# A change to a kernel

A Trainium2 kernel in raw Bass. Each change is traced through the code before it is run; then its result is given, and at the end why.

## The inputs

The reference program's inputs, by name, type and shape:

~~~text
x: float32 [2, 1024, 256]
ctx_1024: float32 [2, 64, 256]
mask_BxSxS2_bk1: bool [2, 1024, 64]
L0_attn_w_q: float32 [16, 256, 64]
L0_attn_w_k: float32 [16, 256, 64]
L0_attn_w_v: float32 [16, 256, 64]
L0_attn_w_o: float32 [1024, 256]
L0_xattn_W_kv: float32 [256, 512]
L0_xattn_b_kv: float32 [512]
L0_xattn_W_q: float32 [256, 256]
L0_xattn_b_q: float32 [256]
L0_xattn_W1: float32 [256, 1024]
L0_xattn_b1: float32 [1024]
L0_xattn_W2: float32 [1024, 256]
L0_xattn_b2: float32 [256]
L0_ffn_Wr: float32 [256, 8]
L0_ffn_br: float32 [8]
L0_ffn_W1: float32 [8, 256, 1024]
L0_ffn_b1: float32 [8, 1024]
L0_ffn_W2: float32 [8, 1024, 256]
L0_ffn_b2: float32 [8, 256]
L1_attn_W_qkv: float32 [256, 768]
L1_attn_b_qkv: float32 [768]
L1_attn_W_proj: float32 [256, 256]
L1_attn_b_proj: float32 [256]
L1_xattn_wq: float32 [256, 256]
L1_xattn_wk: float32 [256, 256]
L1_xattn_wv: float32 [256, 256]
L1_xattn_wo: float32 [256, 256]
L1_ffn_clip_x: float32 [1]
L1_ffn_clip_down: float32 [1]
L1_ffn_w_gate: float32 [704, 256]
L1_ffn_w_up: float32 [704, 256]
L1_ffn_w_down: float32 [256, 704]
~~~

## The kernel

This version passes the check below. Parts that the changes do not touch are left out, as marked.

~~~python
from contextlib import ExitStack
import concourse.bass as bass
from concourse import mybir
F32 = mybir.dt.float32
FR = mybir.dt.float32r
BF = mybir.dt.bfloat16
U8 = mybir.dt.uint8
I32 = mybir.dt.int32
ALU = mybir.AluOpType
ACT = mybir.ActivationFunctionType
AX = mybir.AxisListType
B, S, D, T = 2, 1024, 256, 2048
NT = T // 128
EPS = 1e-5
MAGIC = 12582912.0
# ... lines 16 to 24 stand in the diff
              "f_hpr f_sm f_par f_s1 f_res f_hp dve").split()
class Count:
    def __init__(self, sem):
        self.sem, self.n = sem, 0
    def up(self):
        self.n += 1
        return self.n
def pump(steps, n):
    for _ in range(n):
        while steps:
            try:
                next(steps[0])
                break
            except StopIteration:
                steps.pop(0)
class Work:
    def __init__(self):
        self.parts, self.left = [], 0
    def add(self, steps, n):
# ... lines 44 to 52 left out
def program(nc, A, out):
    ctx = ExitStack()
    with ctx:
        s = {n: ctx.enter_context(nc.semaphore(n)) for n in SEMAPHORES}
        def sb(c, name, shape, dt=F32):
            return c.enter_context(nc.sbuf_tensor(name, shape, dt))
        PS = ctx.enter_context(nc.psum_tensor("PS", [128, 8, 512], F32))
        def mm(e, o, l, r, start, stop, shared=False):
            return e.matmul(o, l, r, start=start, stop=stop, skip_group_check=shared)
        def mm3(e, o, l, r, first, last, shared=False):
            (lh, ll), (rh, rl) = l, r
            mm(e, o, lh, rh, first, False, shared)
            mm(e, o, ll, rh, False, False, shared)
            return mm(e, o, lh, rl, False, last, shared)
        kp = "(k p) n -> p k n"
        ident = sb(ctx, "ident", [128, 128])
        X = sb(ctx, "X", [128, NT, D])
        cols = sb(ctx, "cols", [128, A["cols"].shape[1]])
        st_s = sb(ctx, "st_s", [128, NT, 6])
        st_a = sb(ctx, "st_a", [128, NT, 2])
# ... lines 73 to 93 stand in the diff
        c.close()
        rows = sb(ctx, "rows", [128, 5, D])
        ones = sb(ctx, "ones", [128, 128])
        xh, xl = sb(ctx, "xh", [128, 2, T], FR), sb(ctx, "xl", [128, 2, T], FR)
# ... lines 98 to 101 left out
        V1 = sb(ctx, "s_V", [128, 8, 16, 32])
# ... lines 103 to 107 left out
        c_aT = sb(cm, "c_aT", [128, T])
        m_wr = sb(cm, "m_wr", [128, 2, 8])
        m_wrh, m_wrl = sb(cm, "m_wrh", [128, 2, 8], FR), sb(cm, "m_wrl", [128, 2, 8], FR)
        m_b2 = sb(cm, "m_b2", [8, D])
# ... lines 112 to 131 stand in the diff
        f_w = [sb(ctx, f"f_w{i}", [128, 6, D]) for i in range(2)]
        f_ws = sb(ctx, "f_ws", [128, 3, 14])
# ... lines 134 to 185 left out
        def norm_steps(e, own, tiles, waits):
# ... lines 187 to 234 left out
        R = [slice(0, 64), slice(64, 128)]
        ROW = [slice(64, 65), slice(0, 1)]
        N_G = 128
# ... lines 238 to 241 left out
        Y_B = ((7, 6, 3, 2), (2, 3, 4, 5))
# ... lines 243 to 245 left out
        def pe_l0(e):
            def turned(b):
                for i in range(4):
                    j0 = 8 * b + 2 * i
# ... lines 250 to 298 left out
            def totals(n, half, bk):
                e.wait_ge(s["a_add"], 14 * (n + 1))
                for a in range(2):
                    t = mm(e, PS[64 * a:64 * a + 64, bk, :], a_one[:, :],
                           a_sum[2 * (n % 2) + a][:, half * 512:half * 512 + 512], True, True)
                t.then_inc(s["a_dn"], 1)
            def first_pair(n, b):
# ... lines 306 to 329 stand in the diff
            first_pair(0, 0)
            for b in range(B):
                n0, m = 8 * b, 0
                for v in range(32):
                    q, j, js = v // 8, v % 8, slice((v % 8) * 128, (v % 8 + 1) * 128)
# ... lines 335 to 344 left out
                    t.then_inc(s["a_vp"], 1)
                    if m < 16 and (v >= 10 and v % 5 < 4 if b else v % 3 != 1):
                        natural(n0, m)
                        m += 1
# ... lines 349 to 355 stand in the diff
                    a, k = t // 8, t % 8
                    if x == 0:
                        e.wait_ge(s["a_ve"], 32 * (b + 1))
                        e.wait_ge(s["a_zero"], 12)
# ... lines 360 to 365 left out
                    ks, ms = slice(k * 128, (k + 1) * 128), list(maxima_at(t)) if nxt else []
# ... lines 367 to 393 left out
                for f in range(N_G * (b + 1) - 4, N_G * (b + 1) - 2):
                    weigh(f)
                weigh(N_G * (b + 1) - 2)
# ... lines 397 to 402 stand in the diff
                    totals(n0 + 7, half, half)
                if b == 0:
# ... lines 405 to 411 stand in the diff
                    e.wait_ge(s["t_tr"], 4 * b + i + 1)
                    e.activation(a_xh[:, :, i * 256:i * 256 + 256], PS[:, 4 + i % 2, :].rearrange("p (k n) -> p k n", k=2),
                                 ACT.Copy).then_inc(s["t_xh"], 1)
            def proj(n, u, bk):
                i, cs = n % 2, slice((u % 2) * 512, (u % 2) * 512 + 512)
                e.wait_ge(s["a_pj"], 4 * n + u + 1)
                for a in range(2):
                    if u < 2:
                        ins = e.activation(KH[i][a][R[a], cs], PS[R[a], bk, :], ACT.Copy)
                    else:
                        ins = e.activation(QS[i][a][R[a], cs], PS[R[a], bk, :], ACT.Copy, scale=0.125)
                ins.then_inc(s["a_qk"], 1)
            def query(n, a):
# ... lines 425 to 443 left out
            for b in range(B):
# ... lines 445 to 453 left out
                for x in range(N_G):
# ... lines 455 to 472 left out
                    if nxt and t in (8, 12):
                        query(n + 1, t // 12)
                    if nxt and t == 14:
                        max_rows(n + 1)
                emptied(16 * b + 15)
# ... lines 478 to 483 stand in the diff
                    h = a_xh[:, :, i * 256:i * 256 + 256]
                    e.wait_ge(s["t_xh"], 4 * b + i + 1)
                    e.tensor_tensor(a_xl[:, :, i * 256:i * 256 + 256], PS[:, 4 + i % 2, :].rearrange("p (k n) -> p k n", k=2),
                                    h.bitcast(F32), ALU.subtract).then_inc(s["t_xl"], 1)
            def low(n, u, bk):
                i, cs = n % 2, slice((u % 2) * 512, (u % 2) * 512 + 512)
                e.wait_ge(s["a_qk"], 4 * n + u + 1)
                for a in range(2):
                    if u < 2:
                        ins = e.tensor_tensor(KL[i][a][R[a], cs], PS[R[a], bk, :], KH[i][a][R[a], cs].bitcast(F32),
                                              ALU.subtract)
                    else:
                        ins = e.scalar_tensor_tensor(QS[i][a][R[1 - a], cs], PS[R[a], bk, :], 0.125,
# ... lines 497 to 509 left out
            def inverse(n, half, bk):
                for c in range(2):
                    r = PS[:, bk, c * 256:c * 256 + 256]
                    e.wait_ge(s["a_dn"], 2 * n + half + 1)
                    e.reciprocal(r, r).then_inc(own.sem, 1)
                    t = own.up()
                    yield
                z = a_Z[:, n % 8, half * 512:half * 512 + 512]
                e.wait_ge(own.sem, t)
# ... lines 519 to 532 stand in the diff
            e.wait_ge(s["a_wp"], 1)
            e.tensor_tensor(a_wl[:, :], a_wr[:, :], a_wh[:, :].bitcast(F32), ALU.subtract).then_inc(s["a_wp"], 1)
            turned(0)
            first_pair(0)
            for b in range(B):
                n0 = 8 * b
# ... lines 539 to 545 stand in the diff
                    for u in ((0, 1), (2,), (3,))[t] if nxt and t < 3 else ():
                        low(n + 1, u, U_B[u])
                    ms = list(maxima_at(t)) if nxt else []
                    for m in ms[:2]:
# ... lines 550 to 552 left out
                    if x >= 16 and t in (8, 9, 13, 14):
                        pump([quotient], 2 if t in (8, 13) else 1)
                    for m in ms[2:]:
                        maximum(n + 1, m)
# ... lines 557 to 565 stand in the diff
                    hi, lo = VW[q][:, 0:512], VW[q][:, 512:1024]
                    if q == 0:
                        e.wait_ge(s["a_vr"], 64 * (b + 1))
                    if b and q == 0:
                        e.wait_ge(s["a_s"], 2 * N_G)
                    e.tensor_copy(hi, a_wv[:, q, :]).then_inc(s["a_vw"], 1)
                    e.wait_ge(s["a_vw"], 2 * (4 * b + q) + 1)
                    e.tensor_tensor(lo, a_wv[:, q, :], hi.bitcast(F32), ALU.subtract).then_inc(s["a_vw"], 1)
# ... lines 574 to 609 left out
        def sp_l0(e):
            def tokens(g):
# ... lines 612 to 625 left out
            for n in range(16):
# ... lines 627 to 639 left out
                for a in range(2):
                    e.dma_start(QM[i][a][ROW[a], :].bitcast(F32),
                                a_mh[8 * a:8 * a + 8, i, :].bitcast(F32)).then_inc(s[f"row{i}"], 16)
                if n == 7:
                    e.wait_ge(s["a_pv"], N_G)
                    e.wait_ge(s["a_add"], 112)
# ... lines 646 to 651 stand in the diff
        last_of = {x: 8 * (1 + max(i for i, jb in enumerate(jobs) if jb[0] == x)) for x in range(-1, 8)}
# ... lines 653 to 665 left out
        for g in range(4):
# ... lines 667 to 669 left out
            at(n + 2, "gated bias", g, 1)
        for x in range(-1, 6):
            at(last_of[x] + LAG, "weights", x)
# ... lines 673 to 679 stand in the diff
                    who = "m_gT" if what[0] == "gates turned" else "m_b7"
                    count[who] += 1
                    b7_free[what] = before
                    before = b7[what] = (who, count[who])
# ... lines 684 to 752 stand in the diff
                    ex, g = jobs[jb]
                    W, cs, fs = Ws[(ex + 1) % 2], slice(g * 512, g * 512 + 512), slice(f * 128, f * 128 + 128)
                    if f == 0:
                        e.wait_ge(s["m_w2"], 2 * (ex + 2))
# ... lines 757 to 766 left out
                    t.then_inc(s["m_a"], 1)
                m = n - LAG
                if 0 <= m < N_SEQ:
                    jb, f = divmod(m, N_F)
# ... lines 771 to 776 stand in the diff
                        o = PS[:, 2 * (jb % 2) + q // 2, (q % 2) * 256:(q % 2) * 256 + 256]
                        l = slice(q * 128, q * 128 + 128)
# ... lines 779 to 784 stand in the diff
                    who, v = b7_free[what]
                    e.wait_ge(s[who], v)
                    if what[0] == "turn":
                        _, turn, g, half = what
# ... lines 789 to 806 left out
                    else:
                        _, g, half = what
                        who, v = b7["gates turned", g]
                        e.wait_ge(s[who], v)
                        e.wait_ge(s["c_l2"], 32)
                        for q in range(2):
                            j = 4 * g + 2 * half + q
                            t = mm(e, PS[:, 7, q * 256:(q + 1) * 256], gT[:, j * 128:(j + 1) * 128], m_b2[:, :], True, True)
# ... lines 815 to 845 stand in the diff
                    ex, r = jobs[jb][0], n % R_M
                    func, bcol = (ACT.Gelu, C_B1 + f) if ex < 0 else (ACT.Relu, C_MB1 + 8 * ex + f)
                    e.wait_ge(s["m_a"], n + 1)
                    if n >= R_M:
                        e.wait_ge(s["m_y"], n - R_M + 1)
                    e.activation(m_gh[r][:, :], PS[:, 4 + n % 3, :], func, bias=cols[:, bcol:bcol + 1]).then_inc(s["m_gh"], 1)
# ... lines 852 to 857 stand in the diff
                        e.wait_ge(s["m_p7"], b7_pe[what])
                        e.activation(xh[:, :, j * 128:(j + 2) * 128], PS[:, 7, :].rearrange("p (k n) -> p k n", k=2),
                                     ACT.Copy).then_inc(s["m_h7"], 1)
                    elif what[0] == "gates turned":
                        e.wait_ge(s["m_p7"], b7_pe[what])
# ... lines 863 to 865 left out
        def gate_steps(e, own, h):
            js = slice(8 * h, 8 * h + 8)
# ... lines 868 to 939 left out
            e.tensor_tensor(gt, dd, bc(GG), ALU.mult).then_inc(own.sem, 1)
            t = own.up()
            yield
            e.wait_ge(own.sem, t)
# ... lines 944 to 986 stand in the diff
                e.wait_ge(s["m_y"], 8 * jb + 8)
                for q in range(4):
                    j = 4 * g + q
                    ps = PS[:, 2 * (jb % 2) + q // 2, (q % 2) * 256:(q % 2) * 256 + 256]
                    if ex < 0:
                        e.wait_ge(s["c_xb"], j + 1)
                        e.tensor_tensor(X[:, j, :], ps, X[:, j, :], ALU.add).then_inc(s["m_fin"], 1)
# ... lines 994 to 1000 left out
            for n in range(max(plan) + 1):
# ... lines 1002 to 1004 left out
                    e.tensor_tensor(m_gl[r][:, :], m_g0[r][:, :], m_gh[r][:, :].bitcast(F32), ALU.subtract).then_inc(s["m_gl"], 1)
                m = n - LAG
                if 0 <= m < N_SEQ:
# ... lines 1008 to 1011 left out
                    if f == N_F - 1:
# ... lines 1013 to 1018 stand in the diff
                        slow.add(norm_steps(e, own, tiles, {j: xat[j] for j in tiles}), 25)
                    elif what[0] == "turn":
                        j = 4 * what[2] + 2 * what[3]
                        h = xh[:, :, j * 128:(j + 2) * 128]
                        e.wait_ge(s["m_h7"], turns[what])
# ... lines 1024 to 1041 left out
                for i in range(10 if slow.left else 7 if 0 in gated else 9):
                    if slow.left:
                        slow.step()
                    if gates.left and (i % 2 == 0 or not slow.left):
                        gates.step()
# ... lines 1047 to 1059 stand in the diff
                e.tensor_tensor(W["w1l"][:, :, :], raw1[:, :, :], W["w1h"][:, :, :].bitcast(F32),
                                ALU.subtract).then_inc(s["m_w1"], 1)
                e.wait_ge(s["m_r2"], 16 * (k + 1))
                e.tensor_copy(W["w2h"][:, :, :], raw2[:, :, :]).then_inc(s["m_w2"], 1)
                e.wait_ge(s["m_w2"], 2 * k + 1)
# ... lines 1065 to 1070 left out
                e.tensor_tensor(X[:, j, :], X[:, j, :], rows[:, 1, :], ALU.add).then_inc(s["c_xb"], 1)
            split(1)
            for n in sorted(plan):
                for what in plan[n]:
                    if what[0] == "weights":
                        split(what[1] + 3)
                    elif what[0] == "prepare":
                        e.wait_ge(s["m_y"], last_of[-1])
                        for i, (hi, lo) in enumerate(((s_vh, s_vl), (s_wh, s_wl))):
                            e.wait_ge(s["s_wrl"], 16 * (i + 1))
                            e.tensor_copy(hi[:, :], s_wr[:, :]).then_inc(s["s_w"], 1)
                            e.wait_ge(s["s_w"], 2 * i + 1)
# ... lines 1083 to 1095 stand in the diff
                    e.wait_ge(s["m_w1"], 2 * k)
                e.dma_start(raw1[:, :, :], w1.rearrange(kp, p=128)).then_inc(s["m_r1"], 16)
                if k:
                    e.wait_ge(s["m_w2"], 2 * k)
                e.dma_start(raw2[:, :, :], w2.rearrange(kp, p=128)).then_inc(s["m_r2"], 16)
# ... lines 1101 to 1146 left out
        count = {"s_b7": 0, "s_nr": 0, "t_xl": 16, "x_ql": 0}
        for what in order:
# ... lines 1149 to 1163 left out
        def turned(e, i, bk):
# ... lines 1165 to 1169 left out
        def project(e, j0, bk):
            for i in range(2):
                b, j = divmod(j0 + i, 8)
                for g in range(2):
                    t = mm(e, PS[:, bk, i * 256:i * 256 + 256], Zs[b][:, g, j * 128:(j + 1) * 128], s_wp[:, g, :], g == 0, g == 1)
            return t
        def query(e, g, m, bk):
            cs, ms = slice(g * 512, g * 512 + 512), slice(m * 128, m * 128 + 128)
# ... lines 1178 to 1513 left out
                    e.tensor_copy(s_wh[:, :], s_wr[:, :]).then_inc(s["s_w"], 1)
                    e.wait_ge(s["s_w"], 2 * g + 3)
                    e.tensor_tensor(s_wl[:, :], s_wr[:, :], s_wh[:, :].bitcast(F32), ALU.subtract).then_inc(s["s_w"], 1)
# ... lines 1517 to 2081 left out
    bq, bk = i["L1_attn_b_qkv"][0:256], i["L1_attn_b_qkv"][256:512]
# ... lines 2083 to 2124 left out
~~~

## The check

Each version is built for the chip and then run in the instruction-level simulator with its race detector on. The run must end, and the outputs must be finite and agree with the reference within bounds. A version can fail by a data race, a semaphore race, a deadlock, NaN or inf, wrong values, a read of memory that it has not written, or a refusal by the build. The simulator fills memory that was never written with NaN and refuses most reads of bytes that still belong to an earlier tile.

## Change 1, to the kernel above

~~~diff
--- before.py
+++ after.py
@@ -16,9 +16,9 @@
 IR = [128] * 5 + [64]
 C_BK, C_BQ, C_B1, C_MB1, C_LQ, C_LK = 0, 2, 4, 12, 76, 80
 SEMAPHORES = ("normed io0 io1 io2 io3 t_xl a_max t_tr a_wp a_pj a_low a_cp a_mhd a_nz a_n a_rw a_exp a_z a_pv a_add a_dn "
-              "a_wo a_ve a_yd a_y ident a_vw a_vp a_zero row0 row1 a_s t_xh a_qk a_wr a_vr cols c_l1 c_kv c_wqs c_qe c_q "
-              "c_kT c_sub c_s c_E c_e0 c_aT c_vd c_et c_ol c_o m_w2 m_g0 m_a m_gl m_fin m_y m_gate c_l2 m_p7 c_exp c_oh "
-              "m_gh m_h7 m_gT c_l0 rows c_xb m_b7 m_r1 m_w1 m_r2 s_wrl s_w s_z1 s_wpl s_g0 s_g1 s_g2 s_g3 s_n s_exp s_i "
+              "a_y a_wo a_ve a_yd c_kT c_qe c_vd ident a_vw a_vp a_zero row0 row1 a_s t_xh a_qk a_wr rows c_kv a_vr cols "
+              "c_l1 c_l0 c_l2 c_wqs c_q c_s c_sub c_exp c_E c_e0 c_et c_aT c_o c_oh c_ol m_fin m_w2 m_g0 m_a m_gl m_y "
+              "m_gate m_p7 m_gh m_h7 m_gT c_xb m_b7 m_r1 m_w1 m_r2 s_wrl s_w s_z1 s_wpl s_g0 s_g1 s_g2 s_g3 s_n s_exp s_i "
               "s_st s_b7 s_za s_pv s_red x_lk x_lv x_pl s_zm s_p7 s_ip x_qh s_hi s_zd0 s_zd1 s_mhd f_l0 f_l1 f_iv f_qv "
               "x_ql s_nr s_xb x_lq x_lh x_K0 x_K1 x_lm f_qp x_fp x_ev x_z x_lo x_zT x_o x_n0 x_n1 x_t x_min x_s x_q x_ft "
               "x_sub x_ex x_res f_max x_rcp x_mx f_dv f_sp f_xr f_xq f_xt f_h f_gu f_hq f_y f_yp f_cl f_e4 f_sil f_up f_hr "
@@ -73,21 +73,22 @@
         st_r = sb(ctx, "st_r", [128, 5, NT])
         c = ExitStack()
         a_V = sb(c, "a_V", [128, 8, 1024])
-        a_Z = sb(c, "a_Z", [128, 8, S])
         QS = [[sb(c, f"a_QS{i}{j}", [128, S], FR) for j in range(2)] for i in range(2)]
         KH = [[sb(c, f"a_KH{i}{j}", [128, S], FR) for j in range(2)] for i in range(2)]
         QM = [[sb(c, f"a_QM{i}{j}", [128, S], FR) for j in range(2)] for i in range(2)]
         KL = [[sb(c, f"a_KL{i}{j}", [128, S], FR) for j in range(2)] for i in range(2)]
+        a_sum = [sb(c, f"a_sum{i}", [128, S]) for i in range(4)]
+        a_one = sb(c, "a_one", [128, 64])
+        a_nm = sb(c, "a_nm", [128, 2, 16])
+        a_mh = sb(c, "a_mh", [16, 2, 128], FR)
+        sb(c, "a_gap", [128, 32])
+        a_Z = sb(c, "a_Z", [128, 8, S])
         N_P = 5
         a_P = sb(c, "a_P", [128, N_P, S])
         a_wo = a_P[:, 3:5, :].rearrange("p a (c n) -> p (a c) n", n=D)
         a_wv = a_P[:, 0:2, :].rearrange("p a (c n) -> p (a c) n", n=512)
-        a_sum = [sb(c, f"a_sum{i}", [128, S]) for i in range(4)]
         a_wr = sb(c, "a_wr", [128, 512])
         a_wh, a_wl = sb(c, "a_wh", [128, 512], FR), sb(c, "a_wl", [128, 512], FR)
-        a_one = sb(c, "a_one", [128, 64])
-        a_nm = sb(c, "a_nm", [128, 2, 16])
-        a_mh = sb(c, "a_mh", [16, 2, 128], FR)
         with ExitStack() as c1:
             a_xh, a_xl = sb(c1, "a_xh", [128, 2, S], FR), sb(c1, "a_xl", [128, 2, S], FR)
         a_wo1 = sb(c, "a_wo1", [128, 8, D])
@@ -112,20 +113,21 @@
         m_L, m_D, m_G = (sb(cm, f"m_{x}", [128, NT, 8]) for x in ("L", "D", "G"))
         m_sc = sb(cm, "m_sc", [128, 8, NT])
         c = ExitStack()
-        c_wq, c_wqh, c_wql = sb(c, "c_wq", [128, 2, D]), sb(c, "c_wqh", [128, 2, D], FR), sb(c, "c_wql", [128, 2, D], FR)
+        c_wq = sb(c, "c_wq", [128, 2, D])
         c_wkv = sb(c, "c_wkv", [128, 2, 512])
         c_ct = sb(c, "c_ct", [128, 2, 128])
-        c_kT = sb(c, "c_kT", [128, 2, 128])
-        c_v = sb(c, "c_v", [128, D])
-        c_qT = sb(c, "c_qT", [128, 2, T])
-        c_sm = sb(c, "c_sm", [128, 3, NT])
         c_E = V1[:, 0:4, :, :].rearrange("p a h n -> p (a h n)").rearrange("p (j n) -> p j n", n=128)
+        c_qT = V1[:, 4:8, :, :].rearrange("p a h n -> p (a h n)").rearrange("p (k n) -> p k n", k=2)
         c.close()
         c = ExitStack()
         R_M, N_F, LAG = 4, 8, 2
         m_g0 = [sb(c, f"m_g{i}", [128, 512]) for i in range(R_M)]
         m_gh = [sb(c, f"m_gh{i}", [128, 512], FR) for i in range(R_M)]
         m_gl = [sb(c, f"m_gl{i}", [128, 512], FR) for i in range(R_M)]
+        c_wqh, c_wql = sb(c, "c_wqh", [128, 2, D], FR), sb(c, "c_wql", [128, 2, D], FR)
+        c_kT = sb(c, "c_kT", [128, 2, 128])
+        c_v = sb(c, "c_v", [128, D])
+        c_sm = sb(c, "c_sm", [128, 3, NT])
         gT = c_aT[0:8, :]
         c.close()
         cm.close()
@@ -306,24 +308,45 @@
                 e.wait_ge(s["a_z"], 32 * b)
                 for u, bk in enumerate(F_B):
                     proj(n, u, bk)
-            def project(b):
-                e.wait_ge(s["a_wo"], 16 * (b + 1))
-                if b == 0:
-                    e.wait_ge(s["a_ve"], 64)
-                else:
-                    e.wait_ge(s["a_exp"], 4 * N_G)
-                    e.wait_ge(s["a_z"], 64)
-                wo = (a_wo, a_wo1)[b]
-                for j0 in (0, 4):
-                    for ps in (range(7), (7,)):
-                        e.wait_ge(s["a_nz"], 16 * b + (14 if len(ps) > 1 else 15 + j0 // 4))
-                        for j in range(j0, j0 + 4):
-                            if j >= 4 and len(ps) > 1:
-                                e.wait_ge(s["a_yd"], 8 * b + j - 3)
-                            for p in ps:
-                                t = mm(e, PS[:, Y_B[b][j % 4], 0:256], a_Z[:, p, j * 128:(j + 1) * 128], wo[:, p, :], p == 0, p == 7)
-                            if p == 7:
-                                t.then_inc(s["a_y"], 1)
+            def out_tile(b, j, ps):
+                for p in ps:
+                    t = mm(e, PS[:, Y_B[b][j % 4], 0:256], a_Z[:, p, j * 128:(j + 1) * 128], (a_wo, a_wo1)[b][:, p, :],
+                           p == 0, p == 7)
+                if p == 7:
+                    t.then_inc(s["a_y"], 1)
+            def project_first():
+                e.wait_ge(s["a_wo"], 16)
+                e.wait_ge(s["a_ve"], 64)
+                e.wait_ge(s["a_nz"], 16)
+                for j in range(8):
+                    if j >= 4:
+                        e.wait_ge(s["a_yd"], j - 3)
+                    out_tile(0, j, range(8))
+            def project_last():
+                e.wait_ge(s["a_wo"], 32)
+                e.wait_ge(s["a_z"], 64)
+                e.wait_ge(s["t_xl"], 12)
+                e.wait_ge(s["a_nz"], 30)
+                for j in range(4):
+                    out_tile(1, j, range(7))
+                context_keys(e)
+                e.wait_ge(s["a_nz"], 31)
+                for j in range(4):
+                    out_tile(1, j, (7,))
+                e.wait_ge(s["a_nz"], 32)
+                for j in range(4, 8):
+                    e.wait_ge(s["a_yd"], 8 + j - 3)
+                    out_tile(1, j, range(8))
+                    if j == 4:
+                        for i, bk in enumerate((0, 1, 6, 0)):
+                            if i == 2:
+                                e.wait_ge(s["c_kT"], 1)
+                            if i == 3:
+                                e.wait_ge(s["c_qe"], 1)
+                            context_query(e, i // 2, i % 2, bk)
+                    if j == 5:
+                        e.wait_ge(s["c_vd"], 1)
+                        context_scores(e, 0, 7)
             e.wait_ge(s["ident"], 16)
             turned(0)
             e.wait_ge(s["t_xl"], 4)
@@ -349,7 +372,7 @@
                     if v == 25 + 5 * b:
                         rows_turned(n0)
                 if b:
-                    project(0)
+                    project_first()
                 for x in range(N_G):
                     g, n, t = N_G * b + x, n0 + x // 16, x % 16
                     nxt = n + 1 < n0 + 8
@@ -397,6 +420,12 @@
                 weigh(N_G * (b + 1) - 1)
                 if b == 0:
                     turned(1)
+                else:
+                    e.wait_ge(s["normed"], 8)
+                    for i in range(4):
+                        if i >= 2:
+                            e.wait_ge(s["t_xl"], 8 + i - 1)
+                        context_tokens(e, i, 4 + i % 2)
                 e.wait_ge(s["a_max"], N_G * (b + 1))
                 e.wait_ge(s["a_mhd"], n0 + 8)
                 for half in range(2):
@@ -405,7 +434,7 @@
                     e.wait_ge(s["t_xl"], 8)
                     e.wait_ge(s["a_nz"], 14)
                     first_pair(8, 1)
-            project(1)
+            project_last()
         def act_l0(e):
             def turned(b):
                 for i in range(4):
@@ -478,6 +507,8 @@
                 if b == 0:
                     turned(1)
                     first_pair(8)
+            for i in range(4):
+                context_tokens_high(e, i, 4 + i % 2)
         def dve_l0(e, own):
             def turned(b):
                 for i in range(4):
@@ -519,14 +550,12 @@
                 e.wait_ge(s["a_z"], 4 * n + 4)
                 e.tensor_tensor(z, z, PS[:, bk, :], ALU.mult).then_inc(s["a_nz"], 1)
                 yield
-            def project(b):
-                for jj in range(8 * b, 8 * b + 8):
-                    e.wait_ge(s["a_y"], jj + 1)
-                    e.scalar_tensor_tensor(X[:, jj, :], X[:, jj, :], 2.0, PS[:, Y_B[b][jj % 4], 0:256],
-                                           ALU.mult, ALU.add).then_inc(s["a_yd"], 1)
-                    if jj % 4 == 3:
-                        pump([norm_steps(e, own, list(range(jj - 3, jj + 1)),
-                                         {i: (s["a_yd"], i + 1) for i in range(jj - 3, jj + 1)})], 99)
+            def out_tile(b, jj):
+                e.wait_ge(s["a_y"], jj + 1)
+                e.scalar_tensor_tensor(X[:, jj, :], X[:, jj, :], 2.0, PS[:, Y_B[b][jj % 4], 0:256],
+                                       ALU.mult, ALU.add).then_inc(s["a_yd"], 1)
+            def norm(j0):
+                return norm_steps(e, own, list(range(j0, j0 + 4)), {i: (s["a_yd"], i + 1) for i in range(j0, j0 + 4)})
             e.memset(a_one[:, :], 1.0)
             e.wait_ge(s["a_wr"], 16)
             e.tensor_copy(a_wh[:, :], a_wr[:, :]).then_inc(s["a_wp"], 1)
@@ -539,7 +568,10 @@
                 for m in range(16):
                     maximum(n0, m)
                 if b:
-                    project(0)
+                    for j in range(8):
+                        out_tile(0, j)
+                        if j % 4 == 3:
+                            pump([norm(j - 3)], 99)
                 for x in range(N_G):
                     n, t = n0 + x // 16, x % 16
                     nxt = n + 1 < n0 + 8
@@ -557,9 +589,27 @@
                 if b == 0:
                     turned(1)
                     first_pair(8)
+                else:
+                    for i in range(4):
+                        context_tokens_low(e, i, 4 + i % 2)
                 for half in range(2):
                     pump([inverse(n0 + 7, half, half)], 3)
-            project(1)
+            e.wait_ge(s["rows"], 16)
+            e.wait_ge(s["c_kv"], 2)
+            e.tensor_tensor(c_v[:, :], PS[:, 7, 0:256], rows[:, 0, :], ALU.add).then_inc(s["c_vd"], 1)
+            for j in range(8, 12):
+                out_tile(1, j)
+            pump([norm(8)], 99)
+            softmax = context_softmax(e, own, 0, 7)
+            for j in range(12, 16):
+                out_tile(1, j)
+                if j in (13, 14):
+                    pump([softmax], 2 if j == 13 else 3)
+            slow = [norm(12)]
+            for g in range(2):
+                for m in range(2):
+                    pump(slow, 7)
+                    context_out_low(e, g, m, 2 + m)
         def pool_l0(e):
             def value_weights(b):
                 for q in range(4):
@@ -646,6 +696,14 @@
                     e.dma_start(a_wo[:, :, :], A["w_o"].rearrange("(c p) n -> p c n", p=128)).then_inc(s["a_wo"], 16)
             e.wait_ge(s["a_pj"], 64)
             e.dma_start(a_wo1[:, :, :], A["w_o"].rearrange("(c p) n -> p c n", p=128)).then_inc(s["a_wo"], 16)
+            e.wait_ge(s["a_pv"], 2 * N_G)
+            e.wait_ge(s["a_add"], 224)
+            e.dma_start(c_wkv[:, :, :], A["c_wkv"].rearrange(kp, p=128)).then_inc(s["c_l1"], 16)
+            e.dma_start(c_ct[:, :, :], A["ctxT"].rearrange(kp, p=128)).then_inc(s["c_l1"], 16)
+            e.dma_start(c_wq[:, :, :], A["c_wq"].rearrange(kp, p=128)).then_inc(s["c_l0"], 16)
+            e.dma_start(rows[:, :, :], A["rows"].partition_broadcast(128)).then_inc(s["rows"], 16)
+            e.dma_start(m_wr[:, :, :], A["m_wr"].rearrange(kp, p=128)).then_inc(s["c_l2"], 16)
+            e.dma_start(m_b2[:, :], A["m_b2"]).then_inc(s["c_l2"], 16)
         jobs = [(-1, g) for g in range(4)]
         jobs += [(x, g) for gg in ((0, 1), (2, 3)) for x in (0, 1) for g in gg]
         jobs += [(x, g) for x in range(2, 8) for g in range(4)]
@@ -673,7 +731,7 @@
         at(8 * 30, "prepare")
         N_SEQ = 8 * len(jobs)
         b7, b7_free, turns = {}, {}, {}
-        count, before = {"m_b7": 0, "m_gT": 0}, ("c_sub", 2)
+        count, before = {"m_b7": 0, "m_gT": 0}, ("c_ol", 8)
         for n in sorted(plan):
             for what in plan[n]:
                 if what[0] in ("turn", "logits", "gates turned", "gated bias"):
@@ -684,69 +742,138 @@
                     if what[0] == "turn":
                         turns[what] = len(turns) + 1
         b7_pe = {what: i + 1 for i, what in enumerate(b7)}
-        def pe_rest(e):
-            e.wait_ge(s["normed"], 16)
-            for i in range(8):
-                if i >= 2:
-                    e.wait_ge(s["t_xl"], 8 + i - 1)
-                for j in range(2):
-                    for k in range(2):
-                        t = e.transpose(PS[:, 6 + i % 2, k * 256 + j * 128:k * 256 + (j + 1) * 128],
-                                        X[:, 2 * i + j, k * 128:(k + 1) * 128], ident[:, :])
-                t.then_inc(s["t_tr"], 1)
+        EARLY = {0: [("tokens", 4, 7), ("tokens", 5, 2)], 1: [("tokens", 6, 3), ("tokens", 7, 7)],
+                 2: [("query", 2, 0, 2), ("query", 2, 1, 3)], 3: [("query", 3, 0, 7), ("query", 3, 1, 2)],
+                 5: [("scores", 1, 3)], 8: [("turned", 2, 7)], 9: [("out", 2, 0, 7)], 10: [("out", 2, 1, 7)],
+                 11: [("turned", 3, 0)], 12: [("out", 3, 0, 1), ("out", 3, 1, 7)]}
+        def context_tokens(e, i, bk):
+            e.wait_ge(s["normed"], 2 * i + 2)
+            for j in range(2):
+                for k in range(2):
+                    t = e.transpose(PS[:, bk, k * 256 + j * 128:k * 256 + (j + 1) * 128],
+                                    X[:, 2 * i + j, k * 128:(k + 1) * 128], ident[:, :])
+            t.then_inc(s["t_tr"], 1)
+        def context_tokens_high(e, i, bk):
+            e.wait_ge(s["t_tr"], 8 + i + 1)
+            e.activation(xh[:, :, i * 256:i * 256 + 256], PS[:, bk, :].rearrange("p (k n) -> p k n", k=2),
+                         ACT.Copy).then_inc(s["t_xh"], 1)
+        def context_tokens_low(e, i, bk):
+            h = xh[:, :, i * 256:i * 256 + 256]
+            e.wait_ge(s["t_xh"], 8 + i + 1)
+            e.tensor_tensor(xl[:, :, i * 256:i * 256 + 256], PS[:, bk, :].rearrange("p (k n) -> p k n", k=2),
+                            h.bitcast(F32), ALU.subtract).then_inc(s["t_xl"], 1)
+        def context_keys(e):
             e.wait_ge(s["c_l1"], 32)
             for m in range(2):
                 for k in range(2):
-                    t = mm(e, PS[:, 0, m * 128:(m + 1) * 128], c_wkv[:, k, m * 128:(m + 1) * 128], c_ct[:, k, :],
+                    t = mm(e, PS[:, 6, m * 128:(m + 1) * 128], c_wkv[:, k, m * 128:(m + 1) * 128], c_ct[:, k, :],
                            k == 0, k == 1)
             t.then_inc(s["c_kv"], 1)
             for b in range(B):
                 for k in range(2):
-                    t = mm(e, PS[64 * b:64 * b + 64, 1, 0:256], c_ct[:, k, b * 64:(b + 1) * 64], c_wkv[:, k, 256:512],
+                    t = mm(e, PS[64 * b:64 * b + 64, 7, 0:256], c_ct[:, k, b * 64:(b + 1) * 64], c_wkv[:, k, 256:512],
                            k == 0, k == 1)
             t.then_inc(s["c_kv"], 1)
+        def context_query(e, g, m, bk):
+            cs, ms = slice(g * 512, g * 512 + 512), slice(m * 128, m * 128 + 128)
             e.wait_ge(s["c_wqs"], 2)
-            for b in range(B):
-                for g in (2 * b, 2 * b + 1):
-                    e.wait_ge(s["t_xl"], 8 + 2 * g + 2)
-                    cs = slice(g * 512, g * 512 + 512)
-                    for m in range(2):
-                        i, ms = 2 * g + m, slice(m * 128, m * 128 + 128)
-                        if i >= 3:
-                            e.wait_ge(s["c_qe"], i - 2)
-                        for k in range(2):
-                            t = mm3(e, PS[:, 2 + i % 3, :], (c_wqh[:, k, ms], c_wql[:, k, ms]), (xh[:, k, cs], xl[:, k, cs]),
-                                    k == 0, k == 1)
-                        t.then_inc(s["c_q"], 1)
-                e.wait_ge(s["c_kT"], 1)
-                if b:
-                    e.wait_ge(s["c_sub"], 1)
-                for j in range(8):
-                    jj = 8 * b + j
-                    if j % 4 == 0:
-                        e.wait_ge(s["c_qe"], 2 * (jj // 4) + 2)
-                    for k in range(2):
-                        t = mm(e, PS[:, 5, j * 64:(j + 1) * 64], c_qT[:, k, jj * 128:(jj + 1) * 128],
-                               c_kT[:, k, b * 64:(b + 1) * 64], k == 0, k == 1)
-                t.then_inc(s["c_s"], 1)
-            for g in range(4):
-                e.wait_ge(s["c_E"], g // 2 + 1)
-                e.wait_ge(s["c_e0"], g // 2 + 1)
-                if g >= 2:
-                    e.wait_ge(s["c_aT"], g - 1)
+            e.wait_ge(s["t_xl"], 8 + 2 * g + 2)
+            for k in range(2):
+                t = mm3(e, PS[:, bk, :], (c_wqh[:, k, ms], c_wql[:, k, ms]), (xh[:, k, cs], xl[:, k, cs]), k == 0, k == 1)
+            t.then_inc(s["c_q"], 1)
+        def context_query_out(e, g, m, bk):
+            e.wait_ge(s["c_q"], 2 * g + m + 1)
+            e.activation(c_qT[:, m, (g % 2) * 512:(g % 2) * 512 + 512], PS[:, bk, :], ACT.Identity,
+                         bias=cols[:, C_BQ + m:C_BQ + m + 1]).then_inc(s["c_qe"], 1)
+        def context_scores(e, b, bk):
+            e.wait_ge(s["c_qe"], 4 * b + 4)
+            for j in range(8):
+                for k in range(2):
+                    t = mm(e, PS[:, bk, j * 64:(j + 1) * 64], c_qT[:, k, j * 128:(j + 1) * 128],
+                           c_kT[:, k, b * 64:(b + 1) * 64], k == 0, k == 1)
+            t.then_inc(s["c_s"], 1)
+        def context_softmax(e, own, b, bk):
+            ps = PS[:, bk, :].rearrange("p (j n) -> p j n", j=8)
+            e8, js = c_E[:, 8 * b:8 * b + 8, 64 * b:64 * b + 64], slice(8 * b, 8 * b + 8)
+            mx, su, rc = (c_sm[:, i, js] for i in range(3))
+            e.wait_ge(s["c_s"], b + 1)
+            e.tensor_reduce(mx, ps, AX.X, ALU.max).then_inc(own.sem, 1)
+            t = own.up()
+            yield
+            e.wait_ge(own.sem, t)
+            e.tensor_tensor(e8, ps, mx.unsqueeze(2).to_broadcast([128, 8, 64]), ALU.subtract).then_inc(s["c_sub"], 1)
+            yield
+            e.wait_ge(s["c_exp"], b + 1)
+            e.tensor_reduce(su, e8, AX.X, ALU.add).then_inc(own.sem, 1)
+            t = own.up()
+            yield
+            e.wait_ge(own.sem, t)
+            e.reciprocal(rc, su).then_inc(own.sem, 1)
+            t = own.up()
+            yield
+            e.wait_ge(own.sem, t)
+            e.tensor_tensor(e8, e8, rc.unsqueeze(2).to_broadcast([128, 8, 64]), ALU.mult).then_inc(s["c_E"], 1)
+            yield
+        def context_exp(e, b):
+            e8 = c_E[:, 8 * b:8 * b + 8, 64 * b:64 * b + 64]
+            e.wait_ge(s["c_sub"], b + 1)
+            e.activation(e8, e8, ACT.Exp).then_inc(s["c_exp"], 1)
+        def context_turned(e, g, bk):
+            e.wait_ge(s["c_E"], g // 2 + 1)
+            e.wait_ge(s["c_e0"], g // 2 + 1)
+            for q in range(4):
+                t = e.transpose(PS[:, bk, q * 128:(q + 1) * 128], c_E[:, 4 * g + q, :], ident[:, :])
+            t.then_inc(s["c_et"], 1)
+        def context_turned_out(e, g, bk):
+            e.wait_ge(s["c_et"], g + 1)
+            e.activation(c_aT[:, g * 512:(g + 1) * 512], PS[:, bk, :], ACT.Copy).then_inc(s["c_aT"], 1)
+        def context_out(e, g, m, bk):
+            e.wait_ge(s["c_aT"], g + 1)
+            mm(e, PS[:, bk, :], c_v[:, m * 128:(m + 1) * 128], c_aT[:, g * 512:(g + 1) * 512], True, True).then_inc(s["c_o"], 1)
+        def context_out_high(e, g, m, bk):
+            e.wait_ge(s["c_o"], 2 * g + m + 1)
+            e.activation(xh[:, m, g * 512:(g + 1) * 512], PS[:, bk, :], ACT.Copy).then_inc(s["c_oh"], 1)
+        def context_out_low(e, g, m, bk):
+            cs = slice(g * 512, g * 512 + 512)
+            e.wait_ge(s["c_oh"], 2 * g + m + 1)
+            e.tensor_tensor(xl[:, m, cs], PS[:, bk, :], xh[:, m, cs].bitcast(F32), ALU.subtract).then_inc(s["c_ol"], 1)
+        def pe_rest(e):
+            for g in range(2):
+                context_turned(e, g, g)
+            for g in range(2):
+                for m in range(2):
+                    if g:
+                        e.wait_ge(s["c_ol"], m + 1)
+                    else:
+                        e.wait_ge(s["a_yd"], 13 + m)
+                    context_out(e, g, m, 2 + m)
+            e.wait_ge(s["a_yd"], 16)
+            def early(what):
+                if what[0] == "tokens":
+                    _, i, bk = what
+                    if i in (5, 6):
+                        e.wait_ge(s["c_ol"], i - 2)
+                    if i == 7:
+                        e.wait_ge(s["t_xl"], 13)
+                    context_tokens(e, i, bk)
+                elif what[0] == "query":
+                    _, g, m, bk = what
+                    if (g, m) == (2, 1):
+                        e.wait_ge(s["t_xl"], 15)
+                    if (g, m) == (3, 1):
+                        e.wait_ge(s["c_qe"], 5)
+                    context_query(e, g, m, bk)
+                elif what[0] == "scores":
+                    context_scores(e, what[1], what[2])
+                elif what[0] == "turned":
+                    if what[1] == 3:
+                        e.wait_ge(s["m_fin"], 4)
+                    context_turned(e, what[1], what[2])
                 else:
-                    e.wait_ge(s["c_vd"], 1)
-                for q in range(4):
-                    t = e.transpose(PS[:, g % 2, q * 128:(q + 1) * 128], c_E[:, 4 * g + q, :], ident[:, :])
-                t.then_inc(s["c_et"], 1)
-                e.wait_ge(s["c_aT"], g + 1)
-                for m in range(2):
-                    if g == 0:
-                        e.wait_ge(s["c_qe"], 8)
-                    else:
-                        e.wait_ge(s["c_ol"], 2 * g + m - 1)
-                    mm(e, PS[:, 2 + m, :], c_v[:, m * 128:(m + 1) * 128], c_aT[:, g * 512:(g + 1) * 512],
-                       True, True).then_inc(s["c_o"], 1)
+                    _, g, m, bk = what
+                    if m:
+                        e.wait_ge(s["c_ol"], (0, 0, 5, 6)[g])
+                    context_out(e, g, m, bk)
             for n in range(max(plan) + 1):
                 if n < N_SEQ:
                     jb, f = divmod(n, N_F)
@@ -771,6 +898,8 @@
                     ex, r = jobs[jb][0], m % R_M
                     W = Ws[(ex + 1) % 2]
                     e.wait_ge(s["m_gl"], m + 1)
+                    if m == 16:
+                        e.wait_ge(s["c_ol"], 7)
                     for q in range(4):
                         if f == 0 and jb >= 2 and q % 2 == 0:
                             e.wait_ge(s["m_fin"], 4 * (jb - 2) + q + 2)
@@ -779,6 +908,8 @@
                         t = mm3(e, o, (m_gh[r][:, l], m_gl[r][:, l]), (W["w2h"][:, f, :], W["w2l"][:, f, :]),
                                 f == 0 and q % 2 == 0, f == N_F - 1, shared=True)
                     t.then_inc(s["m_y"], 1)
+                for what in EARLY.get(n, []):
+                    early(what)
                 for what in plan.get(n, []):
                     if what not in b7:
                         continue
@@ -815,31 +946,28 @@
                     t.then_inc(s["m_p7"], 1)
         def act_rest(e):
             e.wait_ge(s["cols"], 16)
-            for i in range(8):
-                e.wait_ge(s["t_tr"], 8 + i + 1)
-                e.activation(xh[:, :, i * 256:i * 256 + 256], PS[:, 6 + i % 2, :].rearrange("p (k n) -> p k n", k=2),
-                             ACT.Copy).then_inc(s["t_xh"], 1)
             e.wait_ge(s["c_kv"], 1)
             for m in range(2):
-                ins = e.activation(c_kT[:, m, :], PS[:, 0, m * 128:(m + 1) * 128], ACT.Identity,
+                ins = e.activation(c_kT[:, m, :], PS[:, 6, m * 128:(m + 1) * 128], ACT.Identity,
                                    bias=cols[:, C_BK + m:C_BK + m + 1])
             ins.then_inc(s["c_kT"], 1)
-            for b in range(B):
-                for i in range(4 * b, 4 * b + 4):
-                    g, m = divmod(i, 2)
-                    e.wait_ge(s["c_q"], i + 1)
-                    e.activation(c_qT[:, m, g * 512:(g + 1) * 512], PS[:, 2 + i % 3, :], ACT.Identity,
-                                 bias=cols[:, C_BQ + m:C_BQ + m + 1]).then_inc(s["c_qe"], 1)
-                e8 = c_E[:, 8 * b:8 * b + 8, 64 * b:64 * b + 64]
-                e.wait_ge(s["c_sub"], b + 1)
-                e.activation(e8, e8, ACT.Exp).then_inc(s["c_exp"], 1)
-            for g in range(4):
-                cs = slice(g * 512, (g + 1) * 512)
-                e.wait_ge(s["c_et"], g + 1)
-                e.activation(c_aT[:, cs], PS[:, g % 2, :], ACT.Copy).then_inc(s["c_aT"], 1)
+            for i, bk in enumerate((0, 1, 6, 0)):
+                context_query_out(e, i // 2, i % 2, bk)
+            context_exp(e, 0)
+            for g in range(2):
+                context_turned_out(e, g, g)
+            for g in range(2):
                 for m in range(2):
-                    e.wait_ge(s["c_o"], 2 * g + m + 1)
-                    e.activation(xh[:, m, cs], PS[:, 2 + m, :], ACT.Copy).then_inc(s["c_oh"], 1)
+                    context_out_high(e, g, m, 2 + m)
+            def early(what):
+                if what[0] == "tokens":
+                    context_tokens_high(e, what[1], what[2])
+                elif what[0] == "query":
+                    context_query_out(e, what[1], what[2], what[3])
+                elif what[0] == "turned":
+                    context_turned_out(e, what[1], what[2])
+                elif what[0] == "out":
+                    context_out_high(e, what[1], what[2], what[3])
             for n in range(max(plan) + 1):
                 if n < N_SEQ:
                     jb, f = divmod(n, N_F)
@@ -852,6 +980,10 @@
                     if n >= R_M:
                         e.wait_ge(s["m_gl"], n - R_M + 1)
                     e.activation(m_g0[r][:, :], PS[:, 4 + n % 3, :], func, bias=cols[:, bcol:bcol + 1]).then_inc(s["m_g0"], 1)
+                for what in EARLY.get(n, []):
+                    early(what)
+                if n == 6:
+                    context_exp(e, 1)
                 for what in plan.get(n, []):
                     if what[0] == "turn":
                         j = 4 * what[2] + 2 * what[3]
@@ -944,43 +1076,15 @@
             e.scalar_tensor_tensor(gt, gt, 1e-9, gt, ALU.is_gt, ALU.mult).then_inc(s["m_gate"], 1)
             yield
         def dve_rest(e, own):
-            e.wait_ge(s["normed"], 16)
             e.memset(ones[:, :], 1.0)
-            for i in range(8):
-                h = xh[:, :, i * 256:i * 256 + 256]
-                e.wait_ge(s["t_xh"], 8 + i + 1)
-                e.tensor_tensor(xl[:, :, i * 256:i * 256 + 256], PS[:, 6 + i % 2, :].rearrange("p (k n) -> p k n", k=2),
-                                h.bitcast(F32), ALU.subtract).then_inc(s["t_xl"], 1)
-            e.wait_ge(s["c_l0"], 16)
-            e.tensor_copy(c_wqh[:, :, :], c_wq[:, :, :]).then_inc(s["c_wqs"], 1)
-            e.wait_ge(s["c_wqs"], 1)
-            e.tensor_tensor(c_wql[:, :, :], c_wq[:, :, :], c_wqh[:, :, :].bitcast(F32), ALU.subtract).then_inc(s["c_wqs"], 1)
-            e.wait_ge(s["c_l2"], 32)
-            e.tensor_copy(m_wrh[:, :, :], m_wr[:, :, :]).then_inc(s["c_wqs"], 1)
-            e.wait_ge(s["c_wqs"], 3)
-            e.tensor_tensor(m_wrl[:, :, :], m_wr[:, :, :], m_wrh[:, :, :].bitcast(F32), ALU.subtract).then_inc(s["c_wqs"], 1)
-            e.wait_ge(s["rows"], 16)
-            e.wait_ge(s["c_kv"], 2)
-            e.tensor_tensor(c_v[:, :], PS[:, 1, 0:256], rows[:, 0, :], ALU.add).then_inc(s["c_vd"], 1)
-            for b in range(B):
-                ps = PS[:, 5, :].rearrange("p (j n) -> p j n", j=8)
-                e8, js = c_E[:, 8 * b:8 * b + 8, 64 * b:64 * b + 64], slice(8 * b, 8 * b + 8)
-                mx, su, rc = (c_sm[:, i, js] for i in range(3))
-                e.wait_ge(s["c_s"], b + 1)
-                e.tensor_reduce(mx, ps, AX.X, ALU.max).then_inc(own.sem, 1)
-                e.wait_ge(own.sem, own.up())
-                e.tensor_tensor(e8, ps, mx.unsqueeze(2).to_broadcast([128, 8, 64]), ALU.subtract).then_inc(s["c_sub"], 1)
-                e.wait_ge(s["c_exp"], b + 1)
-                e.tensor_reduce(su, e8, AX.X, ALU.add).then_inc(own.sem, 1)
-                e.wait_ge(own.sem, own.up())
-                e.reciprocal(rc, su).then_inc(own.sem, 1)
-                e.wait_ge(own.sem, own.up())
-                e.tensor_tensor(e8, e8, rc.unsqueeze(2).to_broadcast([128, 8, 64]), ALU.mult).then_inc(s["c_E"], 1)
-            for g in range(4):
-                for m in range(2):
-                    cs = slice(g * 512, g * 512 + 512)
-                    e.wait_ge(s["c_oh"], 2 * g + m + 1)
-                    e.tensor_tensor(xl[:, m, cs], PS[:, 2 + m, :], xh[:, m, cs].bitcast(F32), ALU.subtract).then_inc(s["c_ol"], 1)
+            softmax = context_softmax(e, own, 1, 3)
+            def early(what):
+                if what[0] == "tokens":
+                    context_tokens_low(e, what[1], what[2])
+                elif what[0] == "scores":
+                    pump([softmax], 2)
+                elif what[0] == "out":
+                    context_out_low(e, what[1], what[2], what[3])
             slow, gates, gated, held, xat = Work(), Work(), set(), [], {}
             def finish(jb):
                 ex, g = jobs[jb]
@@ -1013,6 +1117,10 @@
                         held.append(jb)
                 while held and (jobs[held[0]][0] < 0 or jobs[held[0]][1] // 2 in gated):
                     finish(held.pop(0))
+                for what in EARLY.get(n, []):
+                    early(what)
+                if n == 7:
+                    pump([softmax], 3)
                 for what in plan.get(n, []):
                     if what[0] == "norm":
                         tiles = range(4 * what[2], 4 * what[2] + 4)
@@ -1047,13 +1155,24 @@
                         if gates.left % N_GATE == 0:
                             gated.add(len(gated))
         def pool_rest(e):
-            e.wait_ge(s["normed"], 16)
+            e.wait_ge(s["c_l0"], 16)
+            e.tensor_copy(c_wqh[:, :, :], c_wq[:, :, :]).then_inc(s["c_wqs"], 1)
+            e.wait_ge(s["c_wqs"], 1)
+            e.tensor_tensor(c_wql[:, :, :], c_wq[:, :, :], c_wqh[:, :, :].bitcast(F32), ALU.subtract).then_inc(s["c_wqs"], 1)
+            e.wait_ge(s["c_l2"], 32)
+            e.tensor_copy(m_wrh[:, :, :], m_wr[:, :, :]).then_inc(s["c_wqs"], 1)
+            e.wait_ge(s["c_wqs"], 3)
+            e.tensor_tensor(m_wrl[:, :, :], m_wr[:, :, :], m_wrh[:, :, :].bitcast(F32), ALU.subtract).then_inc(s["c_wqs"], 1)
             for b in range(B):
                 e.memset(c_E[:, 8 * b:8 * b + 8, 64 * (1 - b):64 * (2 - b)], 0.0).then_inc(s["c_e0"], 1)
             def split(k):
                 W = Ws[k % 2]
                 if k >= 2:
                     e.wait_ge(s["m_y"], last_of[k - 3])
+                elif k:
+                    e.wait_ge(s["a_y"], 16)
+                else:
+                    e.wait_ge(s["a_dn"], 32)
                 e.wait_ge(s["m_r1"], 16 * (k + 1))
                 e.tensor_copy(W["w1h"][:, :, :], raw1[:, :, :]).then_inc(s["m_w1"], 1)
                 e.wait_ge(s["m_w1"], 2 * k + 1)
@@ -1083,13 +1202,6 @@
                             e.tensor_tensor(lo[:, :], s_wr[:, :], hi[:, :].bitcast(F32), ALU.subtract).then_inc(s["s_w"], 1)
                         e.memset(V1[:, :, :, 16:32], 1.0).then_inc(s["s_z1"], 1)
         def sp_rest(e):
-            e.wait_ge(s["normed"], 16)
-            e.dma_start(rows[:, :, :], A["rows"].partition_broadcast(128)).then_inc(s["rows"], 16)
-            e.dma_start(c_wq[:, :, :], A["c_wq"].rearrange(kp, p=128)).then_inc(s["c_l0"], 16)
-            e.dma_start(c_wkv[:, :, :], A["c_wkv"].rearrange(kp, p=128)).then_inc(s["c_l1"], 16)
-            e.dma_start(c_ct[:, :, :], A["ctxT"].rearrange(kp, p=128)).then_inc(s["c_l1"], 16)
-            e.dma_start(m_wr[:, :, :], A["m_wr"].rearrange(kp, p=128)).then_inc(s["c_l2"], 16)
-            e.dma_start(m_b2[:, :], A["m_b2"]).then_inc(s["c_l2"], 16)
             def load(k):
                 w1, w2 = (A["m_w1"][k - 1], A["m_w2"][k - 1]) if k else (A["c_w1"], A["c_w2"])
                 if k:
~~~

### Trace

1. Hunks in order.
- SEMAPHORES: reordered.
- Allocations: `a_Z` moves behind `a_sum, a_one, a_nm, a_mh` and a new `a_gap`. `c_qT` becomes a view of `V1[:, 4:8]`. `c_wqh, c_wql, c_kT, c_v, c_sm` move behind `m_gl`.
- `pe_l0`: `project` splits into `project_first` and `project_last`, with context work in banks 0, 1, 4-7. Four token transposes follow the last `weigh`.
- `act_l0` and `dve_l0`: matching token copies, the `c_v` add, softmax 0, `norm(12)`, `context_out_low`.
- `sp_l0`: six loads moved earlier behind `a_pv` and `a_add`.
- `count, before` start at `("c_ol", 8)`.
- `EARLY` and the `context_*` helpers carry the second half of the context in MLP steps 0-12.
- Pool takes the `c_wq` and `m_wr` splits; `split` gains waits; `sp_rest` loses its loads.

2. Semaphore names. The removed lines hold `c_l1 c_kv c_wqs c_qe c_q c_kT c_sub c_s c_E c_e0 c_aT c_vd c_et c_ol c_o`, `c_l2 c_exp c_oh c_l0 rows` and others; each appears once in the new lines. `t_tr` stays on PE and `t_xl` on DVE. `c_wqs` moves wholly to Pool. `c_l1` and `c_l2` are each waited on only at their full 32. No mixed counts.

3. Space, in bytes from the base of the first stack. a_V 32768, QS to KL +65536 = 98304, a_sum = 114688, a_one, a_nm and a_mh = 116096, gap = 116224. a_Z spans 116224-148992, a_P ends at 169472, a_wl at 175616, and a_xl at 192000. a_wo1 is 175616-183808. On the other side rows, ones, xh and xl end at 38400. Lines 98-101 and 103-107 are left out, so exact places of raw, Ws, V1 and c_aT are not provable. A layout in which one Ws set covers exactly a_Z and `c_aT` starts at 148992 agrees with the new waits (`a_dn` 32 for split 0, `a_y` 16 for split 1). Then the m tensors (3264 bytes) end at 160448; c_wq, c_wkv and c_ct reach 167616, inside a_P; m_g0 to m_gl end at 185024; c_wqh to c_sm end at 191360.

4. Would Pool's c_wqh write hit a_wo1 while PE projects? On that layout c_wqh starts at 185024, above 183808. It lies over the old a_xl, whose last PE use precedes `a_pv` 256. The sp loads wait on `a_pv` and `a_add` 224 = 14·16, so a_P has no remaining reader. The c_wq splits wait on `c_l0`, issued behind those waits.

5. xh lies over a_V (5632-22016) and xl over a_V and QS. ACT writes xh after `t_tr` 9, incremented by a PE transpose behind the last `weigh`. The tensor-engine page of the Trainium skill says matmuls complete in program order, so V and QS reads are over. The m_g0 write at n=0 covers c_wq and c_wkv; it waits on `m_a`, after PE has waited on `c_wqs` 2 and run context_keys itself. Ordered.

6. Tail of layer 0, banks. Tokens 0-3 use banks 4, 5, 4, 5; i=2 waits `t_xl` 9 and i=3 waits 10. `project_last` waits `t_xl` 12, then writes 2-5 with p=0..6 at `a_nz` 30, when heads through n=14 are divided. Step p=7 for j=0..3 waits 31, and j≥4 waits 32 and `a_yd` 9, 10, 11, 12. Keys go to 6 and 7 after `a_z` 64. Queries go to 0, 1, 6, 0: banks 0 and 1 are free by `a_nz` 32, 6 by `c_kT` 1, 0 again by `c_qe` 1. Scores go to 7 after `c_vd` 1. No overlap on one bank.

7. Can those waits close a cycle? DVE does token lows before inverse(15), matching PE's tokens before totals. DVE's `c_vd` needs `c_kv` 2, which PE issues before it waits on `a_nz` 31. DVE at j=13 needs `c_s` 1, issued after output j=5, that is `a_y` 14, while PE's next waits are `a_yd` 11 and 12, already met. Softmax yields five times and is pumped 2+3; its third step needs `c_exp` 1, given by ACT after `c_sub` 1. `pe_rest` then gets `c_E` 1, and Pool gives `c_e0`. `norm(12)` gets 28 pumps against the 25 used elsewhere for four tiles. No cycle.

8. `pe_rest` before the jobs. Turned g=0, 1 take banks 0, 1 after `c_qe` 4. Outputs take 2 at `a_yd` 13 (tile 12, bank 2) and 3 at 14 (tile 13, bank 3). The second round waits `c_ol` 1 and 2. `a_yd` 16 frees 4 and 5 for jobs.

9. EARLY.
- n=0: tokens 4 in bank 7, softmax 0 done by `c_E` 1. Tokens 5 in bank 2 wait `c_ol` 3.
- n=1: tokens 6 in bank 3 wait `c_ol` 4; tokens 7 in bank 7 wait `t_xl` 13.
- n=2: queries in 2 and 3 wait `t_xl` 14 and 15.
- n=3: query (3,0) in 7 waits 16; (3,1) in 2 waits `c_qe` 5.
- n=5: scores in 3 wait `c_qe` 8.
- n=8: turned in 7 waits `c_E` 2.
- n=9, 10: outputs in 7 wait `c_aT` 3, then `c_ol` 5.
- n=11: turned in 0 waits `m_fin` 4.
- n=12: outputs in 1, and in 7 after `c_ol` 6.

Job 1 starts its outputs in banks 2, 3 at n=10, after `c_E` 2. Job 2 starts at m=16 and waits `c_ol` 7 for bank 1.

10. c_qT holds only two groups. Group 2 overwrites group 0: ACT waits `c_q` 5, and the scores of b=0 precede that query on PE. The shape is 4·16·32 = 2048 = 2·1024. Closed.

11. Early cycles. DVE pumps two softmax steps at n=5, ACT exponentiates at n=6, DVE pumps three at n=7, PE needs them at n=8. `m_fin` 4 comes from DVE at n=9, before PE's n=11. It needs `c_xb` from Pool. The wait that keeps Pool's `X[:, j, :]` add behind the later transposes is in lines 1065-1070, left out; the old kernel also needed one against its transposes.

12. Bank 7's first plan entry waits `c_ol` 8, given after n=12. An entry at n≤12 would stall PE before its own out(3,1). Job 0 finishes at n=9 and its norm takes about 25 steps at up to 10 per trip, so a turn should come later; the exact lines (653-665) are left out.

13. Legality. Pool's new operands are SBUF only, and its FR copies have the form `split` already uses. Every name is defined before the engine programs need it.

14. Nothing printed fails. The remaining risk is in the unseen X-add wait, the unseen plan offsets and the layout. The riskiest new access is Pool's early writes beneath project_last's reads of a_Z and a_wo1, closed by `e.wait_ge(s["a_y"], 16)` and by the placement behind m_gl. The forecast is a pass; a data race is the likeliest alternative.

Verdict before the run: it passes the check (chance of passing: 77 in 100).

### Result

The version passed the check. It also gave the right result on a Trainium2 chip.

## Why change 1 passed

A near version failed with a data race:

~~~text
RaceCondition: Single-core race (core 0)
READ(c_wqh) without proper synchronization with prior op WRITE(m_g1) which is Activation instruction #848, but this READ is only synchronized with Activation instructions through #846.
Prior Instruction I-17504 : ACT Activation out=[dt.float32@m_g1_set:[[512, 128], [1, 512]]] in=[dt.float32@PS_set+2560:[[4096, 128], [1, 512]], dt.float32@cols_set+5:[[84, 128], [1, 1]], 1, 0] func=ActivationFunctionType.Gelu  update:S[m_g0]++1
[cut]
~~~

From that version to this one:

~~~diff
--- before.py
+++ after.py
@@ -114,13 +114,9 @@
         m_sc = sb(cm, "m_sc", [128, 8, NT])
         c = ExitStack()
-        c_wq, c_wqh, c_wql = sb(c, "c_wq", [128, 2, D]), sb(c, "c_wqh", [128, 2, D], FR), sb(c, "c_wql", [128, 2, D], FR)
+        c_wq = sb(c, "c_wq", [128, 2, D])
         c_wkv = sb(c, "c_wkv", [128, 2, 512])
         c_ct = sb(c, "c_ct", [128, 2, 128])
-        c_kT = sb(c, "c_kT", [128, 2, 128])
-        c_v = sb(c, "c_v", [128, D])
-        c_sm = sb(c, "c_sm", [128, 3, NT])
-        c_qT = [V1[:, 4:8, :, :].rearrange("p a h n -> p (a h n)").rearrange("p (k n) -> p k n", k=2),
-                sb(c, "c_qT1", [128, 2, S])]
         c_E = V1[:, 0:4, :, :].rearrange("p a h n -> p (a h n)").rearrange("p (j n) -> p j n", n=128)
+        c_qT = V1[:, 4:8, :, :].rearrange("p a h n -> p (a h n)").rearrange("p (k n) -> p k n", k=2)
         c.close()
         c = ExitStack()
@@ -129,4 +125,8 @@
         m_gh = [sb(c, f"m_gh{i}", [128, 512], FR) for i in range(R_M)]
         m_gl = [sb(c, f"m_gl{i}", [128, 512], FR) for i in range(R_M)]
+        c_wqh, c_wql = sb(c, "c_wqh", [128, 2, D], FR), sb(c, "c_wql", [128, 2, D], FR)
+        c_kT = sb(c, "c_kT", [128, 2, 128])
+        c_v = sb(c, "c_v", [128, D])
+        c_sm = sb(c, "c_sm", [128, 3, NT])
         gT = c_aT[0:8, :]
         c.close()
@@ -784,5 +784,5 @@
         def context_query_out(e, g, m, bk):
             e.wait_ge(s["c_q"], 2 * g + m + 1)
-            e.activation(c_qT[g // 2][:, m, (g % 2) * 512:(g % 2) * 512 + 512], PS[:, bk, :], ACT.Identity,
+            e.activation(c_qT[:, m, (g % 2) * 512:(g % 2) * 512 + 512], PS[:, bk, :], ACT.Identity,
                          bias=cols[:, C_BQ + m:C_BQ + m + 1]).then_inc(s["c_qe"], 1)
         def context_scores(e, b, bk):
@@ -790,5 +790,5 @@
             for j in range(8):
                 for k in range(2):
-                    t = mm(e, PS[:, bk, j * 64:(j + 1) * 64], c_qT[b][:, k, j * 128:(j + 1) * 128],
+                    t = mm(e, PS[:, bk, j * 64:(j + 1) * 64], c_qT[:, k, j * 128:(j + 1) * 128],
                            c_kT[:, k, b * 64:(b + 1) * 64], k == 0, k == 1)
             t.then_inc(s["c_s"], 1)
~~~

The easiest place to break is the set of buffers still read inside the MLP loop. `EARLY` puts `("query", 2, 0, 2)` at n=2 and group 3 at n=3, so PE reads `c_wqh` and `c_wql` after ACT has begun filling the `m_g` ring. The `c = ExitStack()` above `m_g0` follows `c.close()`, so it reuses the bytes of `c_wq`, `c_wkv` and `c_ct`.

In the near version `c_wqh` stood 2048 bytes in, exactly under `m_g1`. The message names that pair: the write reads PS+2560 (bank 5) and cols+5, which is n=1. The late reader is likely query (2,0): its `t_xl` wait of 14 reaches back only to ACT's copy of tokens 5 at n=0. A wait on PE before the read could not help, because the Gelu output would already have replaced the weights. Holding ACT's `m_g1` write back until the last query would deadlock: query (2,1) waits for `t_xl` 15, which needs ACT's copy of tokens 6, and that copy comes after the write.

The line `c_wqh, c_wql = sb(c, "c_wqh", ...` behind `m_gl` gives separate bytes. `c_kT`, `c_v` and `c_sm` move too, since scores at n=5, outputs at n=9 to 12 and the second softmax use them. What stays underneath is finished first: `c_wq` by `c_wqs` 2, `c_wkv` and `c_ct` in `context_keys`. In the original kernel the same overlap was safe, because all queries preceded the loop.

The rule comes from the code's allocation and the message: bytes shared by two lifetimes need the first one's last read ordered before the second's write.

The trace in hindsight. The forecast was right. Step 3 carries most of it: it puts `c_wqh` to `c_sm` at 185024-191360, after the ring's end at 185024. But no step asks whether late `EARLY` reads could meet ring writes, which is the real risk; step 14 ranks other accesses as the riskiest.

Step 5 is false in "The m_g0 write at n=0 covers c_wq and c_wkv": that write is 2048 bytes and covers `c_wq` only; `c_wkv`, 4096 bytes, lies under `m_g1` and `m_g2`. Its ordering argument still holds.

Step 12 is off by one in "An entry at n≤12 would stall PE before its own out(3,1)": PE runs the `EARLY` loop before the `plan` loop of the same n, so at n=12 out(3,1) is already issued, and only an entry at n<12 would stall it.

Steps 3, 4, 11 and 12 rest partly on left-out lines: the base layout, the X-add wait and the plan offsets. The pass shows no race or deadlock there in the simulator, and the chip run gave the right result; neither proves the guessed addresses.

To carry over. When reads of a buffer are moved into a loop that fills reused memory, list every buffer those reads need and check by byte offset that none lies under what the loop has already written.
